# A change to a kernel

A Trainium2 kernel in raw Bass. Each change is traced through the code before it is run; then its result is given, and at the end why.

## The inputs

From the reference program:

~~~python
kernel_name = 'mk_hybrid_d2_jaxref_r8_256fc8'
~~~

The reference program's inputs, by name, type and shape:

~~~text
L0_attn_a_x: float32 [2, 1024, 128]
L0_attn_a_w_in: float32 [384, 128]
L0_attn_a_w_out: float32 [128, 128]
L0_attn_b_norm1_w: float32 [128]
L0_attn_b_norm2_w: float32 [128]
L0_attn_b_g_wq: float32 [128, 128]
L0_attn_b_g_kv_down: float32 [128, 32]
L0_attn_b_g_k_up: float32 [32, 32]
L0_attn_b_g_v_up: float32 [32, 32]
L0_attn_b_g_wo: float32 [128, 128]
L0_attn_b_l_wq: float32 [128, 128]
L0_attn_b_l_wk: float32 [128, 32]
L0_attn_b_l_wv: float32 [128, 32]
L0_attn_b_l_wo: float32 [128, 128]
L0_ffn_w_freq_real: float32 [128, 128]
L0_ffn_w_freq_imag: float32 [128, 128]
L0_ffn_bias: float32 [128]
L1_attn_a_W: float32 [128, 128]
L1_attn_a_b: float32 [128]
L1_attn_b_sf_w: float32 [128, 128]
L1_attn_b_sf_b: float32 [128]
L1_attn_b_mask: float32 [128, 128]
L1_attn_b_wq: float32 [128, 128]
L1_attn_b_bq: float32 [128]
L1_attn_b_wk: float32 [128, 128]
L1_attn_b_bk: float32 [128]
L1_attn_b_wv: float32 [128, 128]
L1_attn_b_bv: float32 [128]
L1_attn_b_wo: float32 [128, 128]
L1_attn_b_bo: float32 [128]
L1_attn_b_ff1_w: float32 [512, 128]
L1_attn_b_ff1_b: float32 [512]
L1_attn_b_ff2_w: float32 [128, 512]
L1_attn_b_ff2_b: float32 [128]
L1_attn_b_g1: float32 [128]
L1_attn_b_b1: float32 [128]
L1_attn_b_g2: float32 [128]
L1_attn_b_b2: float32 [128]
L1_attn_b_g3: float32 [128]
L1_attn_b_b3: float32 [128]
L1_ffn_input_ids: int32 [2, 64]
L1_ffn_gate_w: float32 [16, 128]
L1_ffn_gate_b: float32 [16]
L1_ffn_w13: float32 [16, 128, 128]
L1_ffn_w2: float32 [16, 128, 64]
L1_ffn_w13_s: float32 [128, 128]
L1_ffn_w2_s: float32 [128, 64]
~~~

## The kernel

This version passes the check below. Parts that the changes do not touch are left out, as marked.

~~~python
from contextlib import ExitStack
import numpy as np
import concourse.bass as bass
from concourse import mybir
F32 = mybir.dt.float32
BF16 = mybir.dt.bfloat16
BF16_NP = mybir.dt.np(BF16)
ALU = mybir.AluOpType
ACT = mybir.ActivationFunctionType
AX = mybir.AxisListType
B, S, E = 2, 1024, 128
T = B * S
CH = 512
NC = T // CH
# ... lines 15 to 27 left out
HB = P // 2
# ... lines 29 to 35 left out
NORMS = 13
SHARES = 8
LANE = 20
AW, AG, AL, AR = 0, 1, 2, 3
# ... lines 40 to 55 left out
CCOLS = [("center", 128), ("mean", 128), ("dft_c", 128), ("dft_s", 128), ("dft_ns", 128), ("idft_c", 128), ("idft_ns", 128), ("ident", 128),
# ... lines 57 to 60 left out
def columns(spec):
    at, out = 0, {}
    for name, n in spec:
        out[name] = (at, at + n)
        at += n
    return out, at
# ... lines 67 to 70 left out
def build(nc, xt, wp, vp, cp, bp, rope_q, rope_k, bias_q, bias_k, out):
    ctx = ExitStack()
    with ctx:
        def sb(name, shape, dt):
            return ctx.enter_context(nc.sbuf_tensor(name, shape, dt))
        def sem(name):
            return ctx.enter_context(nc.semaphore(name))
# ... lines 78 to 84 left out
        eps = sb("eps", [P, 6], F32)
# ... lines 86 to 90 left out
        nsq = sb("nsq", [P, NC, CH], F32)
        nrr = sb("nrr", [P, NC, CH], F32)
# ... lines 93 to 113 left out
        half_out = [t[:].rearrange("p c s -> p (c s)") for t in (nsq, nrr)]
# ... lines 115 to 130 left out
        def bank(i):
            return ps[:, i, :]
# ... lines 133 to 143 left out
        def c_(name, rows=P):
            a, b = CAT[name]
            return csb[0:rows, a:b]
# ... lines 147 to 152 left out
            return t[:, c * CH:(c + 1) * CH]
        scr_w = nc.dram_tensor("scr_w", (NE, T), F32, kind="Internal").ap()
        scr_q = nc.dram_tensor("scr_q", (B, 3, NG, D, G, S), BF16, kind="Internal").ap()
        scr_k = nc.dram_tensor("scr_k", (B, NG, D, 3, G, SL), BF16, kind="Internal").ap()
        s_x = [sem(f"x{c}_loaded") for c in range(NC)]
        s_nc = sem("norm_constants_loaded")
        s_w0 = sem("first_weights_loaded")
        s_w = sem("weights_loaded")
        s_cst = sem("constants_loaded")
        s_late = sem("late_weights_and_constants_loaded")
        s_rope = sem("rope_loaded")
        s_set = sem("memory_set")
        s_zero = sem("stack_rows_zeroed")
        s_fa = sem("fourier_a")
        s_fb = sem("fourier_b")
        n_cen = sem("norm_centered")
        n_sq = sem("norm_squared")
# ... lines 170 to 175 stand in the diff
        s_lin = sem("layer_out")
        s_res = sem("residual_done")
        s_mid = sem("residual_mid")
        p_mm = sem("win_proj_in_psum")
        p_1 = sem("part_1")
        p_r1 = sem("rest_1")
        p_2 = sem("part_2")
        p_3 = sem("part_3")
        p_v = sem("win_values_in_psum")
        s_pad = sem("key_padding_stored")
        s_sq = [sem(f"first_query_part_stored{i}") for i in range(3)]
        s_sk = [sem(f"first_key_part_stored{i}") for i in range(3)]
        s_scr = sem("second_parts_stored")
        d_ln = sem("loc_denominator_log")
        d_0 = sem("loc_reciprocal_guess")
        d_u = sem("loc_reciprocal_product")
        d_v = sem("loc_reciprocal_done")
# ... lines 193 to 226 left out
        q = dict(
# ... lines 228 to 232 left out
            ln=sem("head_log"),
# ... lines 234 to 257 left out
        GLOBAL_COUNTS = dict(mm=8, t=8, rot=8, sq=8, var=8, ln=8, r=8, q=4, kn=4, kz=9, v=4, vf=4, sc=144, ex=144, mk=40,
# ... lines 259 to 262 left out
        WAS = {a: {k: sum(n.get(k, 0) for n in (WINDOW_COUNTS, GLOBAL_COUNTS, LOCAL_COUNTS)[0:a]) for k in q}
# ... lines 264 to 275 left out
        def nrm(n):
            return [
                (x, z, "ln", None, None, (s_x, None)),
                (x, z, "ln", None, None, (s_res, U_AW)),
                (x, h, "ln", None, None, (s_res, U_F0)),
                (h, z, "rms", "n1", None, None),
                (h, z, "rms", "n2", None, (s_res, U_AG)),
                (x, z, "ln", None, None, (s_res, U_AL)),
                (x, z, "ln", None, None, (s_res, U_F1)),
                (x, z, "ln", None, None, (s_res, U_LOC)),
                (x, h, "ln", None, None, (s_res, U_M0)),
                (h, z, "ln", "g1", "b1", None),
                (h, z, "ln", "g2", "b2", (s_res, U_SF)),
                (h, z, "ln", "g3", "b3", (s_res, U_AR)),
                (x, z, "ln", None, None, (s_res, U_FF)),
            ][n]
        N_OF = {AW: 0, AG: 3, AL: 4, AR: 10}
        TWINS = {2: (3, 1e-6, 3), 8: (9, 1e-5, 4)}
        def second(n, c):
# ... lines 295 to 304 stand in the diff
            return 4 * (n - (n > 3) - (n > 4) - (n > 9)) + c + 1
        def squared_up_to(n, c):
            return 4 * (n - (n > 3) - (n > 9)) + c + 1
        EARLY = {AW: 3, AG: 3, AL: 2, AR: 3}
        COPIES = {AW: 8, AG: 8, AL: 4, AR: 8}
        DEN_BANK = {AW: (0, 4), AG: (2, 4), AL: (0, 4), AR: (2, 4)}
        DIVISIONS = {AW: 5, AG: 5, AL: 6, AR: 5}
        def part_of(a, late):
            lo, hi = (CH * EARLY[a], T) if late else (0, CH * EARLY[a])
            w = (hi - lo) // 4
            return lo, w, CH * EARLY[a] // 4 if late else 0
        def divided_up_to(a, c):
            lo, w, _ = part_of(a, 0)
            if c < EARLY[a]:
                return -(-CH * (c + 1) // w)
            return 4 + (c - EARLY[a] + 1)
        def pair(a, m):
            return 2 * ((m + (2 if a == AG else 1)) % 3)
        def wait_source(eng, n, c):
            s, k = nrm(n)[5]
# ... lines 325 to 356 left out
        LAST = (max(i for i, s in enumerate(SETS) for t, q0, _, _ in s if q0 < CH), NS - 1)
# ... lines 358 to 361 left out
        def diagonal(i):
            return [off for t, q0, _, off in SETS[i] if q0 == P * t]
        MASKED = [i for i in range(NS) if diagonal(i)]
        def masked_up_to(n):
            return n // NS * len(MASKED) + sum(i <= n % NS for i in MASKED)
# ... lines 367 to 382 left out
        def _(sp):
# ... lines 384 to 398 left out
            def shares(i):
# ... lines 400 to 402 left out
                def load(n, wide):
                    c, j = PAIRS[n]
                    k = ITEMS * i + n
                    room, _ = share_of(i, n)
# ... lines 407 to 518 left out
        def _(pool):
# ... lines 520 to 536 left out
            def normed_heads(a):
                was = WAS[a]
                for m in range(2 * NC):
# ... lines 540 to 543 left out
                    nc.gpsimd.tensor_tensor(ch(kn if m % 2 else qd, c), rt_[:, 0], rt_[:, 2], ALU.mult)\
# ... lines 545 to 555 left out
            def even_pair_numerators(a, b):
                was = WAS[a]
                pool.wait_ge(q["oc"], was["oc"] + COPIES[a] // 4 * (2 * b + 1))
                nc.gpsimd.tensor_scalar(nums[:, b * S:(b + 1) * S], half_out[0][:, b * S:(b + 1) * S],
                                        c_("part")[:, 0:1], None, ALU.mult).then_inc(q["sel"], 1)
            def relu_attention():
# ... lines 562 to 566 left out
                for n in range(NS * len(PASSES)):
# ... lines 568 to 572 left out
                    if i in MASKED:
                        pool.wait_ge(q["ex"], was["ex"] + n + 1)
                        cells = diagonal_of(probs_of(n)[:, 0:2], i)
                        nc.gpsimd.tensor_tensor(cells, cells, c_("keep").unsqueeze(1).unsqueeze(1)
                                                .broadcast_to(list(cells.shape)), ALU.mult).then_inc(q["mk"], 1)
            def moe_layer(i):
                for a in range(AHEAD):
                    pool.wait_ge(e_a, AHEAD * i + a + 1)
                    nc.gpsimd.tensor_tensor(hidden_of(a), moe[:, 3, a % 2], moe[:, 4, a % 2], ALU.mult).then_inc(e_m, 1)
# ... lines 582 to 602 left out
            for c in range(NC):
                pool.wait_ge(n_r, first_factor(2, c))
                pool.wait_ge(n_z, first(2, c))
                nc.gpsimd.tensor_tensor(ch(h, c), ch(h, c), nsq[:, c], ALU.mult).then_inc(s_h, 1)
            for b in range(B):
                even_pair_numerators(AG, b)
            normed_heads(AL)
            for b in range(B):
                even_pair_numerators(AL, b)
            pool.wait_ge(q["pv"], WAS[AL]["pv"] + 2 * len(PASSES))
            set_value_columns(AR)
            pool.wait_ge(s_cst, 48)
            for v in range(B * KT):
                t = v % KT
                blk = work[:, (4 + v % 2) * S + t * P:(4 + v % 2) * S + (t + 1) * P]
                pool.wait_ge(l_e, v + 1)
                nc.gpsimd.tensor_tensor(blk, blk, c_("offdiag"), ALU.mult).then_inc(l_p, 1)
            moe_layer(0)
            relu_attention()
            moe_layer(1)
# ... lines 623 to 629 stand in the diff
                for c in range(NC):
                    if kind == "ln":
                        act.wait_ge(n_cen, centered_up_to(n, c))
                        nc.scalar.activation(nsq[:, c], bank(c), ACT.Square).then_inc(n_sq, 1)
                    else:
                        wait_source(act, n, c)
                        nc.scalar.activation(nsq[:, c], ch(src, c), ACT.Square).then_inc(n_sq, 1)
                if n in TWINS:
                    _, e2, at = TWINS[n]
                    for c0 in range(0, NC, 2):
                        for c in (c0, c0 + 1):
# ... lines 641 to 647 stand in the diff
                        if n != 2:
                            for c in (c0, c0 + 1):
                                hidden_factor(n, c)
# ... lines 651 to 660 stand in the diff
                    c, t = m // 2, m % 2
                    return wbf[:, t, c // CB, n, (c % CB) * CH:(c % CB + 1) * CH]
                for m in range(2 * NC + 1):
                    if m < 2 * NC:
                        act.wait_ge(p_mm, m + 1)
                        nc.scalar.activation(part(m, 0), bank(m // 2 + 4 * (m % 2)), ACT.Copy).then_inc(p_1, 1)
                    if m:
                        act.wait_ge(p_r1, m)
                        nc.scalar.activation(part(m - 1, 1), rem[:, (m - 1) % 4], ACT.Copy).then_inc(p_2, 1)
            def reciprocal_guess(a, late):
                was, (_, w, at) = WAS[a], part_of(a, late)
                act.wait_ge(q["den"], was["den"] + late + 1)
                bias = {"bias": eps[:, 2:3]} if a == AR else {}
                own = guess[:, at:at + w]
                nc.scalar.activation(own, bank(DEN_BANK[a][late])[:, 0:w], ACT.Ln, **bias).then_inc(q["ld"], 1)
                act.wait_ge(q["ld"], was["ld"] + late + 1)
                nc.scalar.activation(own, own, ACT.Exp, scale=-1.0).then_inc(q["r0"], 1)
            def window_soft():
# ... lines 679 to 687 left out
                for n in range(KT * len(PASSES)):
# ... lines 689 to 692 left out
                    nc.scalar.activation(prob[:, st, hd], bank(n % 2), ACT.Exp, scale=SCALE).then_inc(q["ex"], 1)
# ... lines 694 to 700 left out
            def normed_heads(a):
                was = WAS[a]
                for m in range(2 * NC + 1):
# ... lines 704 to 707 left out
                    if m:
# ... lines 709 to 713 left out
                        nc.scalar.activation(rt_[:, 2], bank(pair(a, m - 1)), ACT.Ln, bias=eps[:, 1:2])\
                            .then_inc(q["ln"], 1)
                        act.wait_ge(q["ln"], was["ln"] + m)
                        nc.scalar.activation(rt_[:, 2], rt_[:, 2], ACT.Exp, scale=-0.5).then_inc(q["r"], 1)
# ... lines 718 to 727 left out
                    if a == AG and 3 <= m < 3 + NC:
                        hidden_factor(2, m - 3)
# ... lines 730 to 738 left out
            def global_soft():
                was = WAS[AG]
                for n in range(NS * len(PASSES)):
                    rotated_consumed(AG, n)
                    for k in range(2):
# ... lines 744 to 746 left out
                        nc.scalar.activation(probs_of(n)[:, 2 * k:2 * k + 2].rearrange("p h s -> p (h s)"),
                                             two(slot(2 * n + k)), ACT.Exp, scale=SCALE).then_inc(q["ex"], 1)
# ... lines 749 to 754 left out
            def local_soft():
# ... lines 756 to 764 left out
                for n in range(2 * len(PASSES)):
                    rotated_consumed(AL, n)
                    for k in range(2):
# ... lines 768 to 771 left out
                        nc.scalar.activation(probs_of(n)[:, 2 * k:2 * k + 2, 0:w],
                                             ps[:, 2 * k:2 * k + 2, 0:w], ACT.Exp, scale=SCALE).then_inc(q["ex"], 1)
# ... lines 774 to 778 left out
            def relu_heads():
                for c in range(NC):
                    act.wait_ge(q["mm"], WAS[AR]["mm"] + 2 * c + 1)
                    nc.scalar.activation(ch(qd, c), bank(c), ACT.Identity, bias=rb[:, 0:1]).then_inc(q["q"], 1)
                for c in range(NC):
                    act.wait_ge(q["v"], WAS[AR]["v"] + c + 1)
                    act.wait_ge(q["kz"], WAS[AR]["kz"] + c + 1)
                    nc.scalar.activation(ch(kn, c), bank(4 + c), ACT.Identity, bias=rb[:, 1:2])\
                        .then_inc(q["kn"], 1)
            def relu_soft():
# ... lines 789 to 794 left out
                for n in range(NS * len(PASSES)):
# ... lines 796 to 799 left out
                    nc.scalar.activation(probs_of(n)[:, 0:2].rearrange("p h s -> p (h s)"),
                                         two(slot(2 * n)), ACT.Relu, scale=SCALE).then_inc(q["ex"], 1)
# ... lines 802 to 808 left out
            def loc_end():
# ... lines 810 to 814 left out
                nc.scalar.activation(guess, bank(0), ACT.Ln, bias=eps[:, 5:6]).then_inc(d_ln, 1)
                act.wait_ge(d_ln, 1)
                nc.scalar.activation(guess, guess, ACT.Exp, scale=-1.0).then_inc(d_0, 1)
                for c in range(1, NC):
                    copy_numerators(c)
            def moe_layer(i):
                act.wait_ge(m_log, i + 1)
                nc.scalar.activation(rt[:, 0:16 * NE], bank(4)[:, 0:16 * NE], ACT.Exp, scale=-1.0)\
# ... lines 823 to 856 left out
            for c in range(NC):
                act.wait_ge(l_xt, c + 1)
                nc.scalar.activation(ch(xtr, c), bank(c), ACT.Identity, bias=v_("loc_b")).then_inc(l_xc, 1)
            for v in range(B * KT):
# ... lines 861 to 867 left out
                nc.scalar.activation(work[:, (4 + v % 2) * S:(5 + v % 2) * S],
                                     work[:, (2 + v % 2) * S:(3 + v % 2) * S], ACT.Exp).then_inc(l_e, 1)
# ... lines 870 to 879 left out
            for c in range(NC):
                for j in range(FF // P):
# ... lines 882 to 885 left out
                    nc.scalar.activation(ffh[:, c % 2, j], bank(j), ACT.Relu,
                                         bias=v_(f"ff1_b{j}")).then_inc(f_r, 1)
# ... lines 888 to 890 left out
        def _(dve):
            nc.vector.memset(eps[:, 0:1], 1e-5).then_inc(s_set, 1)
            nc.vector.memset(eps[:, 1:2], 1e-6).then_inc(s_set, 1)
            nc.vector.memset(eps[:, 2:3], 1e-9)
            nc.vector.memset(eps[:, 3:4], 1e-5 * 1e-6)
            nc.vector.memset(eps[:, 5:6], 1e-7)
            nc.vector.memset(eps[:, 4:5], 1e-5 * 1e-5).then_inc(s_set, 1)
            nc.vector.memzero(ps[:, 6:8, :]).then_inc(s_set, 1)
            def norm(n):
                src, dst, kind, g, b, _ = nrm(n)
                if n in TWINS:
                    _, to, _, g, b, _ = nrm(TWINS[n][0])
                    for c0 in range(0, NC, 2):
                        for c in (c0, c0 + 1):
                            dve.wait_ge(n_r, second_factor(n, c))
                            ins = nc.vector.scalar_tensor_tensor(out=ch(to, c), in0=bank(c), scalar=v_(g), in1=nrr[:, c],
                                                                 op0=ALU.mult, op1=ALU.mult)
                            if b is not None:
                                ins.then_inc(n_half, 1)
                                dve.wait_ge(n_half, c + 1)
                                ins = nc.vector.tensor_scalar(ch(to, c), ch(to, c), v_(b), None, ALU.add)
                            ins.then_inc(n_z, 1)
                        for c in (c0, c0 + 1):
                            if n == 2:
                                nc.vector.tensor_copy(ch(dst, c), bank(c)).then_inc(n_z, 1)
                                continue
                            dve.wait_ge(n_r, first_factor(n, c))
# ... lines 918 to 925 stand in the diff
                    elif g is None:
                        nc.vector.tensor_tensor(ch(dst, c), bank(c), nrr[:, c], ALU.mult).then_inc(n_z, 1)
                    else:
                        nc.vector.scalar_tensor_tensor(out=ch(dst, c), in0=bank(c), scalar=v_(g), in1=nrr[:, c],
                                                       op0=ALU.mult, op1=ALU.mult).then_inc(n_half, 1)
                        dve.wait_ge(n_half, 4 * (n - 9) + c + 1)
                        nc.vector.tensor_scalar(ch(dst, c), ch(dst, c), v_(b), None, ALU.add).then_inc(n_z, 1)
            def residual(u, dst, c, bias=None, src=None):
                dve.wait_ge(s_lin, outputs(u, c))
                if u == U_SF:
                    dve.wait_ge(n_z, first(8, c))
                if u == U_AG:
                    dve.wait_ge(s_h, c + 1)
                last = u in (U_AL, U_FF)
                o = bank(c if u in (U_AW, U_AG, U_AL, U_AR) else 4 + c)
                if bias is None:
                    ins = nc.vector.tensor_tensor(ch(dst, c), o, ch(dst, c), ALU.add)
                else:
                    ins = nc.vector.scalar_tensor_tensor(out=ch(dst, c), in0=o, scalar=v_(bias),
                                                         in1=ch(dst, c), op0=ALU.add, op1=ALU.add)
# ... lines 946 to 950 left out
                nc.vector.tensor_tensor(ch(x, c), ch(x, c), ch(h, c), ALU.add).then_inc(s_res, 1)
# ... lines 952 to 968 left out
            def weight_copies():
                for k in range(2):
                    dve.wait_ge(s_fa, k + 1)
                    nc.vector.tensor_copy(nsq[:, k, 0:128], ps[:, k, 0:128]).then_inc(s_fb, 1)
# ... lines 973 to 986 left out
                nc.vector.tensor_tensor(w_("sf_w"), w_("sf_w"), w_("sf_m"), ALU.mult).then_inc(s_fb, 1)
            def window_maxima():
                def step(k):
# ... lines 990 to 994 left out
                    nc.vector.tensor_scalar(top, bank(5)[0:G * KT, 0:P], -1.0, None, ALU.mult).then_inc(w_n, 1)
# ... lines 996 to 1004 left out
                def add_half(k, half):
# ... lines 1006 to 1009 left out
                    nc.vector.tensor_tensor(cols, bank(2 + half)[:, lo:CH], cols, ALU.add).then_inc(q["oc"], 1)
# ... lines 1011 to 1034 left out
            def group_mask(g):
                return c_("group")[:, g:g + 1]
            def normed_heads(a):
                was = WAS[a]
                def first_group_keys(c):
                    dve.wait_ge(q["kn"], was["kn"] + c + 1)
                    nc.vector.tensor_scalar(kz[:, 0, c * CH:(c + 1) * CH], ch(kn, c), group_mask(0), None, ALU.mult)\
                        .then_inc(q["kz"], 1)
                dve.wait_ge(s_rope, 16 * a)
                for m in range(2 * NC):
                    if m < 2 * NC:
# ... lines 1046 to 1051 left out
                        nc.vector.tensor_tensor(rt_[:, 0], bank(pair(a, m)), rope[:, 0, cols], ALU.mult)
                        nc.vector.tensor_tensor(rt_[:, 1], bank(pair(a, m) + 1), rope[:, 1, cols], ALU.mult)\
                            .then_inc(q["t"], 1)
                        dve.wait_ge(q["t"], was["t"] + m + 1)
                        nc.vector.tensor_tensor(rt_[:, 0], rt_[:, 0], rt_[:, 1], ALU.add).then_inc(q["rot"], 1)
                    if m in (5, 7):
                        first_group_keys((m - 4) // 2)
            def group_keys(a, b, g):
# ... lines 1060 to 1062 left out
                nc.vector.tensor_scalar(kz[:, g, b * S:(b + 1) * S], kn[:, b * S:(b + 1) * S], group_mask(g), None,
                                        ALU.mult).then_inc(q["kz"], 1)
            def global_attention():
# ... lines 1066 to 1073 left out
                for n in range(NS * len(PASSES)):
# ... lines 1075 to 1079 left out
                    if i in MASKED:
                        dve.wait_ge(q["ex"], was["ex"] + 2 * n + 2)
                        cells = diagonal_of(probs_of(n), i)
                        nc.vector.tensor_tensor(cells, cells, c_("keep").unsqueeze(1).unsqueeze(1)
                                                .broadcast_to(list(cells.shape)), ALU.mult).then_inc(q["mk"], 1)
# ... lines 1085 to 1088 left out
            def local_attention():
                was = WAS[AL]
                band = c_("band").unsqueeze(1).unsqueeze(1).broadcast_to([P, G, 4, W_L])
                def add_odd(k):
# ... lines 1093 to 1095 left out
                    nc.vector.tensor_tensor(to[:, :, 0:W_L - HB],
                                            two(6)[:, HB:S].rearrange("p (t s) -> p t s", s=HB)[:, :, 0:W_L - HB],
                                            to[:, :, 0:W_L - HB], ALU.add).then_inc(q["oc"], 1)
                for n in range(2 * len(PASSES)):
                    dve.wait_ge(q["ex"], was["ex"] + 2 * n + 2)
                    cells = probs_of(n)[:, :, 0:4 * W_L].rearrange("p h (t s) -> p h t s", t=4)
                    nc.vector.tensor_tensor(cells, cells, band, ALU.mult).then_inc(q["mk"], 1)
# ... lines 1103 to 1109 left out
            def relu_heads():
                was = WAS[AR]
                for c in range(NC):
                    dve.wait_ge(q["mm"], was["mm"] + 2 * c + 2)
                    nc.vector.tensor_scalar(kz[:, 0, c * CH:(c + 1) * CH], bank(4 + c), rb[:, 1:2], group_mask(0),
                                            ALU.add, ALU.mult).then_inc(q["kz"], 1)
                bv = w_("r_bv")
                for c in range(NC):
                    dve.wait_ge(q["v"], was["v"] + c + 1)
                    nc.vector.tensor_tensor(vd[:, 4 * c:4 * c + 4], bank(c).rearrange("p (t e) -> p t e", t=4),
                                            bv.unsqueeze(1).broadcast_to([P, 4, P]), ALU.add).then_inc(q["vf"], 1)
            def relu_attention():
                was = WAS[AR]
                for n in range(NS * len(PASSES)):
# ... lines 1124 to 1130 left out
                    for off in d:
                        nc.vector.scalar_tensor_tensor(
                            out=to[:, :, off:off + P], in0=src[:, :, off:off + P], scalar=0.0,
                            in1=c_("keep_s").unsqueeze(1).broadcast_to([P, 2, P]), op0=ALU.max, op1=ALU.mult)
                    lo = P if d else 0
                    hi = d[1] if len(d) == 2 else CH
                    ins = nc.vector.tensor_scalar(to[:, :, lo:hi], src[:, :, lo:hi], SCALE, 0.0, ALU.mult, ALU.max)
                    if hi + P < CH:
                        ins = nc.vector.tensor_scalar(to[:, :, hi + P:], src[:, :, hi + P:], SCALE, 0.0,
                                                      ALU.mult, ALU.max)
# ... lines 1141 to 1145 left out
            def odd_pair_numerators(a, cols):
                nc.vector.scalar_tensor_tensor(out=nums[:, cols], in0=half_out[1][:, cols], scalar=c_("part")[:, 1:2],
                                               in1=nums[:, cols], op0=ALU.mult, op1=ALU.add).then_inc(q["whole"], 1)
# ... lines 1149 to 1158 left out
            def attention_end(a, u, dst, bias=None):
                was = WAS[a]
                def reciprocal_of(late):
                    _, w, at = part_of(a, late)
                    den, own, to = bank(DEN_BANK[a][late])[:, 0:w], guess[:, at:at + w], inverse[:, at:at + w]
                    dve.wait_ge(q["r0"], was["r0"] + late + 1)
                    if a == AR:
                        ins = nc.vector.scalar_tensor_tensor(out=to, in0=den, scalar=1e-9, in1=own,
                                                             op0=ALU.add, op1=ALU.mult)
                    else:
                        ins = nc.vector.tensor_tensor(to, den, own, ALU.mult)
                    ins.then_inc(q["u"], 1)
                    dve.wait_ge(q["u"], was["u"] + late + 1)
                    nc.vector.scalar_tensor_tensor(out=to, in0=to, scalar=-2.0, in1=own,
                                                   op0=ALU.add, op1=ALU.mult).then_inc(q["rv"], 1)
                def divide(late, j, n):
                    lo, w, _ = part_of(a, late)
# ... lines 1176 to 1179 left out
                    nc.vector.tensor_tensor(cells, ps[:, 4 * late + j:4 * late + j + n, 0:w], cells, ALU.mult)\
                        .then_inc(q["o"], 1)
                if a == AL:
# ... lines 1183 to 1188 left out
                    residual(u, dst, 0, bias)
                    residual(u, dst, 1, bias)
                    divide(1, 0, 2)
                    divide(1, 2, 2)
                else:
# ... lines 1194 to 1201 left out
                    residual(u, dst, 0, bias)
                    divide(1, 0, 4)
                    residual(u, dst, 1, bias)
                residual(u, dst, 2, bias)
                residual(u, dst, 3, bias)
            def moe_layer(i):
# ... lines 1208 to 1222 left out
                done(nc.vector.tensor_scalar(s_, e, 1.0, None, ALU.add))
# ... lines 1224 to 1227 left out
                done(nc.vector.tensor_tensor(bi[:, :, 0:NE], s_,
                                             w_("gate_b").unsqueeze(1).broadcast_to([P, nt, NE]), ALU.add))
# ... lines 1230 to 1242 left out
                done(nc.vector.tensor_tensor(w8, s_, sel, ALU.mult))
                after()
                done(nc.vector.tensor_reduce(tot, w8, AX.X, ALU.add))
# ... lines 1246 to 1248 left out
                done(nc.vector.scalar_tensor_tensor(out=cw, in0=w8, scalar=ROUTE,
                                                    in1=tot.unsqueeze(2).broadcast_to([P, nt, NE]),
                                                    op0=ALU.mult, op1=ALU.mult))
                assert step[0] == k0 + ROUTE_STEPS
                u = (U_M0, U_M1)[i]
                for n, (c, j) in enumerate(PAIRS):
# ... lines 1255 to 1266 left out
                    else:
# ... lines 1268 to 1270 left out
                        nc.vector.tensor_tensor(product, bank(2 + f % 2), moe[:, 0, f % 2], ALU.mult).then_inc(m_su, 1)
                        dve.wait_ge(m_su, f + 1)
                    dve.wait_ge(m_w[room], 32 * loads)
                    nc.vector.tensor_tensor(moe[:, 2, k % 2], product, share[:, n % SHARES], ALU.mult).then_inc(m_h, 1)
# ... lines 1275 to 1301 left out
            near = c_("near")
            dve.wait_ge(s_late, 32)
            for v in range(B * KT + 1):
                if v < B * KT:
# ... lines 1306 to 1309 left out
                    nc.vector.tensor_tensor(work[:, (v % 2) * S:(v % 2 + 1) * S], two(2 * (v % 2)),
                                            near[:, P * (KT - 1 - t):P * (KT - 1 - t) + S], ALU.mult)\
                        .then_inc(l_w, 1)
                if v:
# ... lines 1314 to 1320 left out
                    else:
                        dve.wait_ge(l_acc, u)
                        nc.vector.tensor_tensor(acc, acc, wt, ALU.add).then_inc(l_acc, 1)
            dve.wait_ge(d_0, 1)
            nc.vector.scalar_tensor_tensor(out=inverse, in0=bank(0), scalar=1e-7, in1=guess,
                                           op0=ALU.add, op1=ALU.mult).then_inc(d_u, 1)
            dve.wait_ge(d_u, 1)
            nc.vector.scalar_tensor_tensor(out=inverse, in0=inverse, scalar=-2.0, in1=guess,
                                           op0=ALU.add, op1=ALU.mult).then_inc(d_v, 1)
            for c in range(NC):
                dve.wait_ge(d_r, c + 1)
                dve.wait_ge(d_n, c + 1)
                nc.vector.tensor_tensor(ch(nums, c), bank(c), ch(nums, c), ALU.mult).then_inc(d_o, 1)
                dve.wait_ge(d_o, c + 1)
                nc.vector.tensor_tensor(ch(x, c), ch(x, c), ch(nums, c), ALU.add).then_inc(s_res, 1)
            norm(7)
            moe_layer(0)
            norm(8)
            for c in range(NC):
                residual(U_SF, h, c, "sf_b")
            norm(10)
            relu_heads()
            relu_attention()
            attention_end(AR, U_AR, h, "r_bo")
            norm(11)
            for c in range(NC):
                residual(U_FF, h, c, "ff2_b")
            norm(12)
            moe_layer(1)
        @block.tensor
        def _(pe):
            def mm(o, l, r, start=True, stop=True):
                return nc.tensor.matmul(o, l, r, start=start, stop=stop, skip_group_check=True)
            def norm(n):
                src, _, kind, _, _, _ = nrm(n)
                if kind == "ln":
                    for c in range(NC):
                        wait_source(pe, n, c)
                        mm(bank(c), c_("center"), ch(src, c)).then_inc(n_cen, 1)
                for c in range(NC):
                    pe.wait_ge(n_sq, squared_up_to(n, c))
                    mm(bank(4 + c), c_("mean"), nsq[:, c]).then_inc(n_var, 1)
            def window_heads():
                for c in range(NC + 1):
                    if c < NC:
                        pe.wait_ge(n_z, c + 1)
                        mm(bank(c), w_("a_wq"), ch(z, c)).then_inc(p_mm, 1)
                        mm(bank(c + 4), w_("a_wk"), ch(z, c)).then_inc(p_mm, 1)
                    if c:
                        pe.wait_ge(p_r1, 2 * c - 1)
                        values_by_token(c - 1, bank(c - 1), w_("a_wv")).then_inc(p_v, 1)
            def values_by_token(c, o, wv):
                r = wv.shape[1]
                for tt in range(4):
                    ins = mm(o[:, tt * r:(tt + 1) * r], z[:, (4 * c + tt) * P:(4 * c + tt + 1) * P], wv)
                return ins
            def weight_products():
                pe.wait_ge(s_w, 16)
                mm(ps[:, 0, 0:128], w_("f_re"), c_("dft_c"), True, False)
                mm(ps[:, 0, 0:128], w_("f_im"), c_("dft_s"), False, True).then_inc(s_fa, 1)
                mm(ps[:, 1, 0:128], w_("f_im"), c_("dft_c"), True, False)
                mm(ps[:, 1, 0:128], w_("f_re"), c_("dft_ns"), False, True).then_inc(s_fa, 1)
                pe.wait_ge(s_fb, 2)
                mm(ps[:, 2, 0:128], nsq[:, 0, 0:128], c_("idft_c"), True, False)
                mm(ps[:, 2, 0:128], nsq[:, 1, 0:128], c_("idft_ns"), False, True).then_inc(s_fa, 1)
                a0 = WAT["g_kup"][0]
                mm(ps[:, 3, 0:96], w_("g_kvd", 32), wsb[0:32, a0:a0 + 96]).then_inc(s_fa, 1)
                mm(ps[:, 6, 0:2], c_("by_head"), vsb[:, VAT["r_bq"]:VAT["r_bq"] + 2]).then_inc(s_fa, 1)
                for k, name in enumerate(OUT_WEIGHTS):
                    ins = mm(ps[:, 7, k * P:(k + 1) * P], c_("dense"), w_(name))
                ins.then_inc(s_fa, 1)
            def window_attention():
# ... lines 1393 to 1399 left out
                def max_unit(m):
# ... lines 1401 to 1410 left out
                    for j in range(4):
                        t = 4 * (u % 2) + j
                        for half in range(2):
                            at = t * P + half * HB
                            ins = mm(o[half * HB:(half + 1) * HB, j * P:(j + 1) * P], qs[0:rows, hd, at:at + HB],
                                     ks[0:rows, hd, at:at + P], False, j == 3)
                    ins.then_inc(w_s, 1)
                def transposed_maxima(k):
                    pe.wait_ge(w_m, MAX_UNITS * (k + 1))
                    nc.tensor.transpose(bank(5)[0:G * KT, 0:P], mxq[:, k % 2, :], c_("ident")).then_inc(w_t, 1)
                def score_unit(n):
# ... lines 1422 to 1429 left out
                    for j in range(4):
                        for half in range(2):
                            at = (4 * st + j) * P + half * HB
                            w = min(P, S - at)
                            ins = mm(o[half * HB:(half + 1) * HB, j * P:j * P + w],
                                     ks[0:rows, hd, PAD + at:PAD + at + HB], qs[0:rows, hd, at:at + w], False, j == 3)
                    ins.then_inc(q["sc"], 1)
                def values(k, st):
# ... lines 1438 to 1443 left out
                    for j in range(4):
                        t = 4 * st + j
                        for half in range(2):
                            rows = slice(half * HB, (half + 1) * HB)
                            at = t * P + half * HB
                            end = min(at + P, S)
                            mid = min(end, (at // CH + 1) * CH)
                            for lo, hi in ((at, mid), (mid, end)):
                                if lo == hi:
                                    continue
                                first = g % 2 == 0 and lo in (half * HB, CH)
                                for hd in range(G):
                                    ins = mm(two(6 - 4 * half)[32 * hd:32 * hd + 32, lo:hi], vr[rows, g % 2, t, hd],
                                             prob[rows, st, hd, j * P + lo - at:j * P + hi - at], first, False)
# ... lines 1458 to 1479 left out
                        max_unit(MAX_AHEAD + n)
                pe.wait_ge(q["ex"], KT * len(PASSES) - 1)
                denominators(AW, 0)
                values(len(PASSES) - 1, 1)
            def normed_heads(a):
                was, n = WAS[a], N_OF[a]
                pe.wait_ge(s_wd, len(DENSE))
                if a == AG:
                    wq, wk = (d_("g_wq"), d_("g_wqr")), (g_kv[:, 0:P], g_kv[:, P:2 * P])
                    wv = g_kv[:, 2 * P:]
                else:
                    wq, wk = (d_("l_wq"), d_("l_wqr")), (d_("l_wk"), d_("l_wkr"))
                    wv = w_("l_wv")
                for m in range(2 * NC + 1):
                    c = m // 2
                    if m < 2 * NC:
                        if m % 2 == 0:
# ... lines 1497 to 1507 stand in the diff
                        mm(bank(pair(a, m)), ws[0], ch(z, c))
                        mm(bank(pair(a, m) + 1), ws[1], ch(z, c)).then_inc(q["mm"], 1)
                    if m and m % 2 == 0:
                        v = c - 1
                        if v < 2:
                            pe.wait_ge(n_z, first(n - 1, 2 + v) if a == AG else 4 * n + 3 + v)
                        else:
                            pe.wait_ge(q["vf"], was["vf"] + v - 1)
                        values_by_token(v, bank(6 + v % 2), wv).then_inc(q["v"], 1)
                    if m:
                        pe.wait_ge(q["sq"], was["sq"] + m)
                        mm(bank(pair(a, m - 1)), c_("head"), rope_t[:, (m - 1) % 4, 1]).then_inc(q["var"], 1)
            def relu_heads():
                was, n = WAS[AR], N_OF[AR]
                for c in range(NC + 1):
                    if c < NC:
                        pe.wait_ge(n_z, 4 * n + c + 1)
# ... lines 1525 to 1534 left out
            def causal_attention(a):
# ... lines 1536 to 1539 left out
                def scores(n):
# ... lines 1541 to 1545 left out
                    for pair in range(2):
                        u = 2 * n + pair
                        if u < 3 and a == AG:
                            pe.wait_ge(q["ln"], was["ln"] + 2 * NC - 2 + u)
# ... lines 1550 to 1555 left out
                        for t, q0, w, off in SETS[i]:
                            for hd in (2 * pair, 2 * pair + 1):
                                rows = slice(32 * hd, 32 * hd + 32)
                                for half in range(2):
                                    at = b * S + t * P + HB * half
                                    ins = mm(bank(slot(u) + hd % 2)[HB * half:HB * (half + 1), off:off + w],
                                             kz[rows, g, at:at + HB], qd[rows, b * S + q0:b * S + q0 + w])
# ... lines 1563 to 1591 left out
            def local_attention():
                was = WAS[AL]
                pe.wait_ge(s_set, 5)
                def scores(n):
# ... lines 1596 to 1600 left out
                    for pair in range(2):
                        u = 2 * n + pair
                        if u < 2:
                            pe.wait_ge(q["ln"], was["ln"] + 2 * NC - 2 + u)
                        else:
                            pe.wait_ge(q["ex"], was["ex"] + u - 1)
                        for j in range(4):
                            k0 = b * S + (4 * (n % 2) + j) * P
                            for half in range(2):
                                at = k0 + HB * half
                                for hd in (2 * pair, 2 * pair + 1):
                                    rows = slice(32 * hd, 32 * hd + 32)
                                    ins = mm(bank(hd)[HB * half:HB * (half + 1), j * W_L:(j + 1) * W_L],
                                             kz[rows, g, at:at + HB], qd[rows, at:at + W_L])
                        ins.then_inc(q["sc"], 1)
                def values(n):
                    b, g = PASSES[n // 2]
                    pe.wait_ge(q["mk"], was["mk"] + n + 1)
                    if n == 0:
                        pe.wait_ge(q["ln"], was["ln"] + 2 * NC)
# ... lines 1621 to 1623 left out
                    for j in range(4):
                        t = 4 * (n % 2) + j
                        for half in range(2):
# ... lines 1627 to 1629 left out
                            for lo, hi in ((q0, cut), (cut, q1)):
                                if lo == hi:
                                    continue
                                first = g % 2 == 0 and (lo in (0, HB, CH))
                                for hd in range(G):
                                    ins = mm(bank(4 + 2 * half + lo // CH)[32 * hd:32 * hd + 32, lo % CH:(hi - 1) % CH + 1],
                                             vq[HB * half:HB * (half + 1), KT * b + t, g // 2, g % 2],
                                             probs_of(n)[HB * half:HB * (half + 1), hd,
                                                            j * W_L + lo - q0:j * W_L + hi - q0], first, False)
# ... lines 1639 to 1647 left out
            def denominators(a, late):
                was, o, (lo, w, _) = WAS[a], bank(DEN_BANK[a][late]), part_of(a, late)
# ... lines 1650 to 1653 left out
                for k in range(2):
                    for j in range(4):
                        ins = mm(o[32 * j:32 * j + 32, 0:w], c_("sel_d")[:, 32 * k:32 * k + 32],
                                 half_out[k][:, lo + w * j:lo + w * (j + 1)], k == 0, k == 1)
                ins.then_inc(q["den"], 1)
            def attention_end(a, wo):
                was = WAS[a]
                def on_rows(late):
                    _, w, at = part_of(a, late)
                    pe.wait_ge(q["rv"], was["rv"] + late + 1)
                    for j in range(4):
                        mm(bank(4 * late + j)[:, 0:w], c_("per_head")[32 * j:32 * j + 32],
                           inverse[32 * j:32 * j + 32, at:at + w]).then_inc(q["each"], 1)
                def project(c):
                    pe.wait_ge(q["o"], was["o"] + divided_up_to(a, c))
                    mm(bank(c), w_(wo), ch(nums, c)).then_inc(s_lin, 1)
                denominators(a, 1)
                on_rows(0)
                project(0)
                if a == AL:
                    project(1)
                    on_rows(1)
                else:
                    on_rows(1)
                    project(1)
                project(2)
                project(3)
            def linear(u, n, lhs):
# ... lines 1682 to 1688 stand in the diff
                    if i + t == 0:
                        pe.wait_ge(s_late, 32)
                    if t % 4 == 0:
                        pe.wait_ge(n_z, 4 * n + t // 4 + 1)
                    ins = mm(bank(4)[:, t * NE:(t + 1) * NE], z[:, t * P:(t + 1) * P], w_("gate_w"))
                ins.then_inc(m_log, 1)
                wg, wu = [w_(name)[:, NPAIR * P:NPAIR * P + INTER] for name in ("w_gate", "w_up")]
                wd = w_("w_down")[:, NPAIR * P:NPAIR * P + P]
                def ahead(a):
                    if a >= 2:
                        pe.wait_ge(e_a, AHEAD * i + a - 1)
                    if a < 2:
                        for o, w in ((bank(a), wg), (bank(2 + a), wu)):
                            for half in range(2):
                                ins = mm(o[HB * half:HB * (half + 1)], w, ch(z, 2 * a + half))
                    else:
                        mm(bank(a % 2), w_("w_gate")[:, (a - 2) * P:(a - 1) * P], ch(z, 0))
# ... lines 1706 to 1719 left out
                def route_rows(c):
                    pe.wait_ge(m_d, ROUTE_STEPS * (i + 1))
                    for tt in range(4):
                        ins = nc.tensor.transpose(bank(4 + c)[0:NE, tt * P:(tt + 1) * P],
                                                  rt[:, (4 * c + tt) * NE:(4 * c + tt + 1) * NE], c_("ident"))
# ... lines 1725 to 1766 left out
            for c in range(NC):
                pe.wait_ge(n_z, 4 * 6 + c + 1)
                mm(bank(c), w_("loc_w"), ch(z, c)).then_inc(l_xt, 1)
                for tt in range(4):
                    t = 4 * c + tt
                    ins = nc.tensor.transpose(bank(4 + c)[:, tt * P:(tt + 1) * P], z[:, t * P:(t + 1) * P],
                                              c_("ident"))
# ... lines 1774 to 1795 left out
            for c in range(NC):
                ins = mm(bank(0)[32 * c:32 * c + 32], c_("ones")[:, 0:32], ch(dacc, c))
            ins.then_inc(l_den, 1)
            pe.wait_ge(d_v, 1)
            for c in range(NC):
                mm(bank(c), c_("first_row")[32 * c:32 * c + 32], inverse[32 * c:32 * c + 32]).then_inc(d_r, 1)
# ... lines 1802 to 1824 left out
def bf16_parts(v):
    out, rest = [], v.astype(np.float32)
    for _ in range(3):
# ... lines 1828 to 1831 left out
def float_constants():
# ... lines 1833 to 1845 left out
    put("mean", np.full((P, P), 1.0 / P))
# ... lines 1847 to 1913 left out
def kernel(**inputs):
# ... lines 1915 to 1980 left out
    args = [nc.dram_tensor(n, a.shape, mybir.dt.from_np(a.dtype), kind="ExternalInput").ap()
            for n, a in arrays.items()]
    args.append(nc.dram_tensor("out_x", (E, T), F32, kind="ExternalOutput").ap())
# ... lines 1984 to 1986 left out
~~~

## The check

Each version is built for the chip and then run in the instruction-level simulator with its race detector on. The run must end, and the outputs must be finite and agree with the reference within bounds. A version can fail by a data race, a semaphore race, a deadlock, NaN or inf, wrong values, a read of memory that it has not written, or a refusal by the build. The simulator fills memory that was never written with NaN and refuses most reads of bytes that still belong to an earlier tile.

## Change 1, to the kernel above

~~~diff
--- before.py
+++ after.py
@@ -170,6 +170,7 @@
         n_var = sem("norm_variance")
         n_ln = sem("norm_log")
         n_r = sem("norm_factor")
+        n_p = sem("norm_factor_by_vector")
         n_half = sem("norm_scaled")
         n_z = sem("norm_done")
         s_h = sem("hidden_scaled")
@@ -295,10 +296,23 @@
             return 4 * n + 4 * (c // 2) + c % 2 + 1
         def first(n, c):
             return second(n, c) + 2
+        SPLIT = [n for n in range(NORMS) if nrm(n)[2] == "ln" and n not in TWINS and n - 1 not in TWINS]
+        def by_vector(n, c):
+            return n in SPLIT and c % 2 == 1
+        def factors(n):
+            return 4 * n - 2 * sum(m < n for m in SPLIT)
+        def powers(n, c):
+            return 2 * sum(m < n for m in SPLIT) + c // 2 + 1
+        def logs(n, c):
+            return factors(n) + (c // 2 if n in SPLIT else c) + 1
+        def second_log(n, c):
+            return second(n, c) - 4 * n + factors(n)
+        def first_log(n, c):
+            return second_log(n, c) + 2
         def second_factor(n, c):
-            return 4 * n + c + 1 if n == 2 else second(n, c)
+            return factors(n) + c + 1 if n == 2 else second_log(n, c)
         def first_factor(n, c):
-            return 4 * n + NC + c + 1 if n == 2 else first(n, c)
+            return factors(n) + NC + c + 1 if n == 2 else first_log(n, c)
         def normed(n, c):
             return second(n - 1, c) if n - 1 in TWINS else 4 * n + c + 1
         def centered_up_to(n, c):
@@ -623,7 +637,7 @@
         @block.scalar
         def _(act):
             def hidden_factor(n, c):
-                act.wait_ge(n_ln, first(n, c))
+                act.wait_ge(n_ln, first_log(n, c))
                 nc.scalar.activation(nsq[:, c], nsq[:, c], ACT.Exp, scale=-0.5).then_inc(n_r, 1)
             def norm(n):
                 src, _, kind, _, _, _ = nrm(n)
@@ -641,7 +655,7 @@
                             act.wait_ge(n_var, squared_up_to(n, c))
                             nc.scalar.activation(nrr[:, c], bank(4 + c), ACT.Ln, scale=1.0 + e2,
                                                  bias=eps[:, at:at + 1]).then_inc(n_ln, 1)
-                            act.wait_ge(n_ln, second(n, c))
+                            act.wait_ge(n_ln, second_log(n, c))
                             nc.scalar.activation(nrr[:, c], nrr[:, c], ACT.Exp, scale=-0.5).then_inc(n_r, 1)
                         for c in (c0, c0 + 1):
                             nc.scalar.activation(nsq[:, c], bank(4 + c), ACT.Ln, bias=eps[:, 0:1]).then_inc(n_ln, 1)
@@ -651,10 +665,11 @@
                     return
                 e = eps[:, 0:1] if kind == "ln" else eps[:, 1:2]
                 for c in range(NC):
-                    i = 4 * n + c
+                    if by_vector(n, c):
+                        continue
                     act.wait_ge(n_var, squared_up_to(n, c))
                     nc.scalar.activation(nrr[:, c], bank(4 + c), ACT.Ln, bias=e).then_inc(n_ln, 1)
-                    act.wait_ge(n_ln, i + 1)
+                    act.wait_ge(n_ln, logs(n, c))
                     nc.scalar.activation(nrr[:, c], nrr[:, c], ACT.Exp, scale=-0.5).then_inc(n_r, 1)
             def parts():
                 def part(m, n):
@@ -918,8 +933,12 @@
                             nc.vector.tensor_tensor(ch(dst, c), bank(c), nsq[:, c], ALU.mult).then_inc(n_z, 1)
                     return
                 for c in range(NC):
-                    i = 4 * n + c
-                    dve.wait_ge(n_r, i + 1)
+                    if by_vector(n, c):
+                        dve.wait_ge(n_var, squared_up_to(n, c))
+                        nc.vector.tensor_scalar(nrr[:, c], bank(4 + c), 1e-5, -0.5, ALU.add, ALU.mult).then_inc(n_p, 1)
+                        dve.wait_ge(n_p, powers(n, c))
+                    else:
+                        dve.wait_ge(n_r, logs(n, c))
                     if kind == "rms":
                         nc.vector.scalar_tensor_tensor(out=ch(dst, c), in0=ch(src, c), scalar=v_(g), in1=nrr[:, c],
                                                        op0=ALU.mult, op1=ALU.mult).then_inc(n_z, 1)
@@ -1497,11 +1516,11 @@
                             pe.wait_ge(n_z, normed(n, c))
                         if a == AG and m < 3:
                             if m == 0:
-                                pe.wait_ge(n_ln, first(n - 1, 1))
+                                pe.wait_ge(n_ln, first_log(n - 1, 1))
                             else:
                                 pe.wait_ge(n_z, first(n - 1, 2 * m - 1))
                         if a == AL and m == 1:
-                            pe.wait_ge(n_ln, 4 * n + 2)
+                            pe.wait_ge(n_ln, logs(n, 1))
                         if m >= 3:
                             pe.wait_ge(q["ln"], was["ln"] + m - 2)
                         ws = wk if m % 2 else wq
@@ -1682,7 +1701,7 @@
                 for c in range(NC):
                     pe.wait_ge(n_z, normed(n, c))
                     if n - 1 in TWINS:
-                        pe.wait_ge(n_ln, first(n - 1, c))
+                        pe.wait_ge(n_ln, first_log(n - 1, c))
                     mm(bank(4 + c), lhs, ch(z, c)).then_inc(s_lin, 1)
             def moe_layer(i, n):
                 for t in range(T // P):
~~~

### Trace

1. The hunks, in order.
 - New semaphore `n_p`.
 - New helpers `SPLIT`, `by_vector`, `factors`, `powers`, `logs`, `second_log`, `first_log`; `second_factor` and `first_factor` are rebased.
 - `hidden_factor` on ScalarE waits `first_log` on `n_ln`.
 - The twin norm on ScalarE waits `second_log`.
 - The plain norm on ScalarE skips chunks chosen by `by_vector` and waits `logs(n, c)`.
 - The plain norm on VectorE waits `n_var`, writes `nrr[:, c]` from `bank(4 + c)` for those chunks, increments and waits `n_p`; other chunks wait `n_r` at `logs`.
 - Three PE waits on `n_ln` are renumbered: two in `normed_heads`, one in `linear`.

2. Which norms split? By the `nrm` table, kind "ln" holds for 0, 1, 2, 5 to 12; 3 and 4 are "rms". `TWINS` has keys 2 and 8, and 9 has n-1 = 8. So `SPLIT` is [0, 1, 5, 6, 7, 10, 11, 12], and in each the chunks 1 and 3 go to VectorE. None of them carries the bias from `eps[:, 1:2]`, so an epsilon of 1e-5 is the proper one.

3. Do the `n_ln` counts agree? Norm 0 makes 2 and norm 1 makes 2, total 4. Twin 2 makes 8, total 12. Norm 4 makes 4, total 16. Norms 5, 6 and 7 bring 18, 20, 22. Twin 8 brings 30, then 10, 11, 12 bring 32, 34, 36. The formula gives `factors(2)` = 8-4 = 4, `factors(4)` = 16-4 = 12, `factors(5)` = 20-4 = 16, `factors(8)` = 32-10 = 22, `factors(10)` = 40-10 = 30, `factors(12)` = 48-14 = 34. All agree. Within norm 0, chunk 0 waits 1 and chunk 2 waits 2, matching two increments.

4. Twin counts. `second_log(8, 0)` = 33-32+22 = 23, the first log of norm 8. `first_log(8, 0)` = 25, the third, after the two second logs. For n = 2, `second_factor(2, c)` gives 5 to 8 and `first_factor(2, c)` gives 9 to 12, which matches four second factors emitted in the twin norm and four from `hidden_factor(2, m - 3)` in the AG heads. The count is exact.

5. PE waits. AG at m = 0 waits `first_log(2, 1)` = second(2, 1)=10, minus 8, plus 4, plus 2 = 8, so both first logs of the first pair are done. AL at m = 1 waits `logs(4, 1)` = 12+1+1 = 14, the log of chunk 1 in norm 4; old code waited 18 on a base of 16, also the second. `linear` after a twin waits `first_log(8, c)`. None exceeds what ScalarE produces, so no new wait is unreachable.

6. `n_p`. `powers(0, 1)` = 1 and `powers(0, 3)` = 2; `powers(5, 1)` = 2*2+1 = 5, after four from norms 0 and 1; `powers(12, 3)` = 14+2 = 16, the total of 8 times 2. VectorE alone increments and waits. This wait matters: the next instruction reads `nrr[:, c]` as `in1`, and the Trainium skill (VectorE: DVE Perf Modes) says the DRAIN does not make a same-engine read-after-write safe. The wait closes it.

7. Could the VectorE wait on `n_var` deadlock? PE's mean matmul for chunk 1 needs `n_sq`, which ScalarE raises in its first loop over all four chunks, needing only `n_cen` from PE. Nothing there waits on the VectorE norm of the same n. No cycle arises.

8. Who else touches `bank(4 + c)` for odd c? The last writer before is the mean matmul, covered by `n_var` at `squared_up_to(n, c)`. Later writers include `window_heads` after `n_z` c+1, `linear` after `normed(n, c)`, the loc transposes after n_z at 24+c+1, and `moe_layer` starting at `bank(4)`, an even chunk. Each is behind the `n_z` that follows the new read on the same VectorE queue. ScalarE at the same time reads banks 4 and 6, VectorE 5 and 7, so there is no shared bank.

9. ScalarE no longer waits `n_var` for chunks 1 and 3. Can it overwrite `nsq[:, 1]` while PE still reads it? The next Square waits `n_cen`, whose centre matmul for norm 1 waits `s_res`; the residual comes through `s_lin` after `n_z`, and that `n_z` follows the VectorE wait on `n_var`. Later uses of `half_out` hang on the attention results, which need `n_z` as well. Ordered.

10. `nrr[:, c]` changes writer for odd chunks. Its former readers include the VectorE norms and, as `half_out[1]`, the PE `denominators`, which precede the mean matmul in PE order. The write-after-read is covered by `n_var`.

11. Legality. The new `tensor_scalar` has one PSUM input, an fp32 SBUF output and two immediates. VectorE may read PSUM, so the operands are fine.

12. What does it compute? The line is `nc.vector.tensor_scalar(nrr[:, c], bank(4 + c), 1e-5, -0.5, ALU.add, ALU.mult)`. By the order of scalars and ops it yields (var + 1e-5) * -0.5. The even chunks yield exp(-0.5 * ln(var + 1e-5)), that is (var + 1e-5) to the power -0.5. For var = 1 these are -0.5 and about 1.0; for var = 4, -2.0 and 0.5. Could a later line raise or negate it? The next use is `nc.vector.tensor_tensor(ch(dst, c), bank(c), nrr[:, c], ALU.mult)`, a plain product, or, in norms 10 and 11, a `scalar_tensor_tensor` whose two ops are both `ALU.mult`. Nothing repairs it.

13. Extent. Chunk 1 is tokens 512 to 1023 and chunk 3 is 1536 to 2047. In norm 0 their `z` has the opposite sign and a magnitude off by 0.5*var^1.5. Seven further norms repeat it, and norm 12 feeds the gate and expert inputs. Half of all columns are wrong, in both batches, on every schedule.

14. Finite or not? The factor itself is finite for finite variance, while the wrong scale could feed an Exp; the loc weights' `ACT.Exp` over `work` follows a Tanh, which bounds it. The magnitudes at any other Exp depend on weights and lines left out. Overflow is possible and not shown.

15. Weighing: counts, banks and orderings hold. The factor expression is certainly wrong. The forecast is finite but wrong outputs, with overflow along the way the lesser possibility.

Verdict before the run: it gives wrong values (chance of passing: 2 in 100).

### Result

The version produced NaN or inf.

~~~text
NonfiniteError: dt.float32@ps_set+2048:[[4096, 128], [1, 256]]_acted has 6179 nonfinite elements, 18.8568115234375%
~~~

## Trying a fix

Step 12 found it: `ALU.mult` makes a product, not the power -0.5. The message's `ps_set+2048`, 128 by 256, matches `bank(4)[:, 0:16 * NE]` under the gate's Exp, likely overflowing in 6179 elements as step 14 allowed. The repair must raise to the power.

~~~diff
--- before.py
+++ after.py
@@ -936,5 +936,5 @@
                     if by_vector(n, c):
                         dve.wait_ge(n_var, squared_up_to(n, c))
-                        nc.vector.tensor_scalar(nrr[:, c], bank(4 + c), 1e-5, -0.5, ALU.add, ALU.mult).then_inc(n_p, 1)
+                        nc.vector.tensor_scalar(nrr[:, c], bank(4 + c), 1e-5, -0.5, ALU.add, ALU.pow).then_inc(n_p, 1)
                         dve.wait_ge(n_p, powers(n, c))
                     else:
~~~

With `ALU.pow` the odd chunks get (var + 1e-5) to the power -0.5, the same factor that Ln and Exp give the even chunks, so the gate logits return to their range. No count, wait or bank changes, and the renumbered waits agree. What remains is whether the build accepts `ALU.pow` as the second operation, and whether the early end of the failed run hid a race. Both are small risks. Chance of passing: 92 in 100.

The patched version was refused by the build.

~~~text
DOES NOT COMPILE: (TensorScalarPtr: I-2393)Source Kernel "kernel:"File "kernel.py",line 938 [INTERNAL_ERROR] [NCC_IXCG864] ISA check failed
 6# 0x0000561F9CFC159B in bin/walrus_driver
[cut]
~~~

### A second try, on top of the first

The run shows that the patch fell short: its replacement for `ALU.mult` is no legal VectorE instruction here. The message, cut at its end, names a `TensorScalarPtr` at line 938 that fails the ISA check. Counted from the change's hunk header, line 938 is the patched `tensor_scalar`. Its input, output and immediates are those that built with `ALU.mult`, so `ALU.pow` sets off the refusal. GpSimd cannot read PSUM, and giving the chunks back to ScalarE would undo the change. The repair here forms the power -0.5 from adds and products. A seed is the float's bits read as int32, times -0.5, plus 1597463007. Three Newton steps refine it in `nrr[:, c]`, with `nsq[:, c]` as scratch, which the mean matmul has finished reading once `n_var` arrives.

~~~diff
--- before.py
+++ after.py
@@ -936,6 +936,20 @@
                     if by_vector(n, c):
                         dve.wait_ge(n_var, squared_up_to(n, c))
-                        nc.vector.tensor_scalar(nrr[:, c], bank(4 + c), 1e-5, -0.5, ALU.add, ALU.pow).then_inc(n_p, 1)
-                        dve.wait_ge(n_p, powers(n, c))
+                        t, y = nsq[:, c], nrr[:, c]
+                        at = [11 * (powers(n, c) - 1)]
+                        def stepped(ins):
+                            ins.then_inc(n_p, 1)
+                            at[0] += 1
+                            dve.wait_ge(n_p, at[0])
+                        stepped(nc.vector.tensor_scalar(t, bank(4 + c), 1e-5, None, ALU.add))
+                        stepped(nc.vector.tensor_scalar(y.bitcast(mybir.dt.int32), t.bitcast(mybir.dt.int32),
+                                                        -0.5, 1597463007.0, ALU.mult, ALU.add))
+                        for _ in range(3):
+                            stepped(nc.vector.scalar_tensor_tensor(out=t, in0=bank(4 + c), scalar=1e-5, in1=y,
+                                                                   op0=ALU.add, op1=ALU.mult))
+                            stepped(nc.vector.scalar_tensor_tensor(out=t, in0=t, scalar=-0.5, in1=y,
+                                                                   op0=ALU.mult, op1=ALU.mult))
+                            stepped(nc.vector.scalar_tensor_tensor(out=y, in0=t, scalar=1.5, in1=y,
+                                                                   op0=ALU.add, op1=ALU.mult))
                     else:
                         dve.wait_ge(n_r, logs(n, c))
~~~

The seed is within about four percent, and three Newton steps bring it to fp32 rounding. Each of the eleven instructions waits for the one before, and `n_p` ends at 176. The next Square into `nsq` follows `n_z`, so the scratch is likely free, though `weight_products` is placed by left-out lines. The main risks are the `bitcast` view, which no printed line uses, and the int32 conversion of the seed. They leave the patch more likely right than not. Chance of passing: 76 in 100.

The patched version passed the check.

The run confirms that adds and products alone supply the factor within the check's bounds, and that the int32 view builds; it was not run on a chip. The patch cures the fault and keeps the odd chunks on VectorE. It gives up the single instruction: eleven now run, each waited for, with `nsq[:, c]` as scratch. The first try's match to the gate's Exp rests on `NE`, a left-out value. The printed values give a second match: `reciprocal_guess(AL, 1)` takes Ln of `bank(4)[:, 0:256]`, since `part_of(AL, 1)` has a width of 256. The message alone does not say which of the two was reached, and the runs show only that the wrong factor led to the nonfinite values.

## Why change 1 failed

A two-op `tensor_scalar` computes exactly what its ops say, so the second op decides whether -0.5 is a factor or an exponent. Before the change ScalarE formed every chunk's factor by Ln and then Exp with `scale=-0.5`, which is the power.

The first try showed a second rule: this build's ISA check refuses the VectorE `tensor_scalar` whose ops are `ALU.add` and `ALU.pow`, though the same operands build with `ALU.mult`. The power therefore has to come from operations that the build accepts.

A chip computing the expression with `ALU.mult` would be wrong too (not run).

The trace in hindsight. Step 12 found the faulty expression. Step 15 went wrong: it forecasts finite outputs and ranks overflow as the lesser possibility. Step 14 is right that overflow was possible, but it names only the location Exp over `work`.

Step 13 had already noted that a broken norm feeds the gate, yet the gate's Exp was never visited. Norms 7 and 12 write `z`, `mm(bank(4)[:, t * NE:(t + 1) * NE], z[:, t * P:(t + 1) * P], w_("gate_w"))` forms logits, and ScalarE takes Exp of their negatives with no maximum subtracted and no clamp in the printed lines. A factor that grows with the variance instead of dividing by its root removes the only printed bound on those logits. The actual magnitudes need the weights, which are not printed.

Step 13's "Half of all columns are wrong" is also not established as the full extent. Causal attention cannot carry the error from chunk 1 into chunk 2, which opens batch 1. The location layer multiplies each tile's row of weights by `near` over all `S` columns of its batch, so it can carry the error from chunks 1 and 3 into chunks 0 and 2; the values of `near` are not printed.

The counts in steps 3 to 6 hold. The patched version keeps the `n_ln` and `n_r` counts and multiplies those of `n_p` by eleven.

To carry over. When a change breaks the factor of a normalisation, follow the normalised tensor to every Exp that has no maximum subtraction or clamp before forecasting finite wrong values. For a two-op `tensor_scalar`, evaluate both ops at a sample variance against the expression it replaces, and do not take it for granted that the engine accepts the op that would make it right.
